# A change to a kernel

A Trainium2 kernel in raw Bass. Each change is traced through the code before it is run; then its result is given, and at the end why.

## The inputs

From the reference program:

~~~python
kernel_name = 'mk_perceiver_d1_seqx_r4_1a2707'
~~~

The reference program's inputs, by name, type and shape:

~~~text
x: float32 [4, 256, 256]
ctx_768: float32 [4, 4096, 192]
L0_xattn_wq: float32 [256, 256]
L0_xattn_bq: float32 [256]
L0_xattn_wk: float32 [256, 192]
L0_xattn_bk: float32 [256]
L0_xattn_wv: float32 [256, 192]
L0_xattn_bv: float32 [256]
L0_xattn_wo: float32 [256, 256]
L0_xattn_bo: float32 [256]
L0_attn_w_qkv: float32 [256, 768]
L0_attn_b_qkv: float32 [768]
L0_attn_w_out: float32 [256, 256]
L0_attn_b_out: float32 [256]
L0_ffn_Wr: float32 [256, 16]
L0_ffn_br: float32 [16]
L0_ffn_W1: float32 [16, 256, 1024]
L0_ffn_b1: float32 [16, 1024]
L0_ffn_W2: float32 [16, 1024, 256]
L0_ffn_b2: float32 [16, 256]
~~~

## The kernel

This version passes the check below. Parts that the changes do not touch are left out, as marked.

~~~python
from contextlib import ExitStack
import numpy as np
import concourse.bass as bass
from concourse import mybir
F32 = mybir.dt.float32
BF16 = mybir.dt.bfloat16
F32R = mybir.dt.float32r
U32 = mybir.dt.uint32
I32 = mybir.dt.int32
ACT = mybir.ActivationFunctionType
ALU = mybir.AluOpType
AX_X = mybir.AxisListType.X
P = 128
BATCH, SEQ, EMB = 4, 256, 256
KV, CTX = 4096, 192
HEADS, HD = 16, 16
TOK = BATCH * SEQ
# ... lines 18 to 24 stand in the diff
KT = KV // P
# ... lines 26 to 35 stand in the diff
HALF = 32
WIN = P + HALF
BANKS, HID, NSEL = 16, 1024, 2
HC = HID // P
SLOT_TILES = NSEL * TOK // P + BANKS - 1
LAST = GROUPS - 1
# ... lines 42 to 48 stand in the diff
EARLY_FROM = 12
S_BANKS = (0, 2)
M_BANKS = (4, 5, 6)
X_BANK, O_BANK = 6, 7
# ... lines 53 to 55 left out
    def up(self):
        self.n += 1
        return self.sem
def side_jobs(n):
    jobs = []
# ... lines 61 to 74 stand in the diff
        jobs.append(("sum", g))
    if at == 10 and 0 <= g < LAST:
        jobs.append(("norm", g))
    b, hg = divmod(g, NG)
# ... lines 79 to 81 left out
S_JOBS = [("k", 0)]
for _n in range(-LEAD, STEPS):
    S_JOBS += ([("s", _n)] if _n >= 0 else []) + side_jobs(_n)
S_NO = {job: n for n, job in enumerate(S_JOBS)}
# ... lines 86 to 92 left out
def v_tiles(j):
    p, i = divmod(j, CH // P)
    return 8 * p + i, 8 * p + CH // P + i
def slot(chunk):
    return (chunk + SLOT_OFF) % SLOTS
# ... lines 98 to 116 left out
class Space:
    def __init__(self, nc, at):
        self.nc, self.at = nc, at
    def tile(self, name, shape, dt=F32):
        n = int(np.prod(shape))
        size = (n * (2 if dt == BF16 else 4) + 31) // 32 * 32
        v = self.nc.alloc_sbuf_tensor_at(name, [P, n], dt, offset=self.at)[:, :]
        self.at += size
        assert self.at <= self.nc.sbuf_usable_end, (name, self.at)
        if len(shape) == 2:
            v = v.rearrange("p (a b) -> p a b", a=shape[0])
        elif len(shape) == 3:
            v = v.rearrange("p (a b c) -> p a b c", a=shape[0], b=shape[1])
        return v
def build(nc, a, out, scratch):
    ctx = ExitStack()
    with ctx:
        def semaphore(name):
            return ctx.enter_context(nc.semaphore(name))
        def semaphores(*names):
            return [semaphore(n) for n in names]
        psum = ctx.enter_context(nc.psum_tensor("psum", [P, 8 * CH], F32))
        def bank(i, n=1):
            return psum[:, i * CH:(i + n) * CH]
        sp_all = Space(nc, (nc.sbuf_base + 31) // 32 * 32)
# ... lines 142 to 147 stand in the diff
        var = sp_all.tile("var", (TT,))
        sq = sp_all.tile("sq", (TT,))
        o_raw = sp_all.tile("o_raw", (SEQ,))
        o_norm = sp_all.tile("o_norm", (NG, SEQ))
        kept = sp_all.at
# ... lines 153 to 163 stand in the diff
        wts = [s1.tile(f"wts{i}", (GH * SEQ,)) for i in range(NW)]
# ... lines 165 to 172 stand in the diff
        orec = s1.tile("orec", (BT, GH))
        inverse = s1.tile("inverse", (SEQ,))
        bk = s1.tile("bk", (NG,))
        bq = s1.tile("bq", (KE,))
# ... lines 177 to 184 stand in the diff
        xn1 = Space(nc, wts_at - TT * EMB * 4).tile("xn1", (TT, EMB))
        s0 = Space(nc, wts_at)
        xT1 = s0.tile("xT1", (KE, TOK))
        qf = s0.tile("qf", (KE, TOK))
# ... lines 189 to 195 left out
        tile_size = s3.tile("tile_size", (TT,))
# ... lines 197 to 203 left out
        before = s3.tile("before", (P,), BF16)
# ... lines 205 to 214 left out
        both = s3.tile("both", (TT, BANKS), BF16)
        earlier = s3.tile("earlier", (TT + 1, BANKS), BF16)
        routed = s3.at
        assert routed <= after_first
        s2 = Space(nc, after_first)
        xn2 = s2.tile("xn2", (TT, EMB))
        xT2 = s2.tile("xT2", (KE, TOK))
        wqkv = s2.tile("wqkv", (KE, 3 * EMB))
        wo2 = s2.tile("wo2", (NG, EMB))
# ... lines 224 to 236 stand in the diff
        wt2 = [s2.tile(f"wt2_{i}", (GH, WIN)) for i in range(3)]
        s2 = Space(nc, after_first - 4 * GH * P * 4)
        wTa = [s2.tile(f"wTa{i}", (GH * P,)) for i in range(2)]
# ... lines 240 to 271 left out
        picked = s4.tile("picked", (2 * TT, EMB))
        dve_seq, pool_seq = semaphores("dve_seq", "pool_seq")
        ld_tok0, ld_tok1, ld_const, ld_wk, ld_wq, ld_w, ld_b, ld_c, ld_kones = semaphores(
# ... lines 275 to 287 stand in the diff
            "pe_lastnorm", "dve_lastnorm", "pe_lastout", "dve_lastx")
        x_free, act_ocopy2, pe_norm2, dve_omul2, dve_norm2, pe_out2 = semaphores(
            "x_free", "act_ocopy2", "pe_norm2", "dve_omul2", "dve_norm2", "pe_out2")
        dve_rows2, pe_early, dve_early, pool_vones2 = semaphores("dve_rows2", "pe_early", "dve_early", "pool_vones2")
        pe_half, dve_mask, pool_mask, pool_edge = semaphores("pe_half", "dve_mask", "pool_mask", "pool_edge")
        pe_s2, dve_s2, dve_nmax, act_w2, pe_ta, pe_tb, act_ta, act_tb, pe_v2 = semaphores(
            "pe_s2", "dve_s2", "dve_nmax", "act_w2", "pe_ta", "pe_tb", "act_ta", "act_tb", "pe_v2")
        dve_rows3, st_rows, pe_t3, act_t3, pe_lg, dve_sub, act_prob, dve_both = semaphores(
            "dve_rows3", "st_rows", "pe_t3", "act_t3", "pe_lg", "dve_sub", "act_prob", "dve_both")
        pool_none, pool_ones, pool_before = semaphores("pool_none", "pool_ones", "pool_before")
        pe_count, pe_rank, dve_owner, dve_atrow, pe_pair, dve_from, dve_to, dve_gate = semaphores(
# ... lines 299 to 301 left out
        pe_x, dve_xT, pe_up, act_h, dve_h, pe_y, dve_y = semaphores(
            "pe_x", "dve_xT", "pe_up", "act_h", "dve_h", "pe_y", "dve_y")
        st_y = [semaphore(f"st_y{i}") for i in range(YRING)]
        pe_gT, dve_gT, pe_b2, dve_b2, dve_out, st_o = semaphores(
# ... lines 306 to 312 stand in the diff
            return S_NO[job] + 1
        def s_bank(job, n=1):
# ... lines 315 to 359 stand in the diff
                    for j in range(BT):
# ... lines 361 to 372 stand in the diff
                bank_pair(job)
                e.wait_ge(dve_rows1, TT)
                for j in range(TT - BT):
                    t = e.transpose(s_bank(job, 2)[:, j * P:(j + 1) * P], xn1[:, BT + j, k * P:(k + 1) * P], identf)
                t.then_inc(pe_s, 1)
            def q_rest(m):
                job, n = ("q", m), (TOK - SEQ) // 2
                bank_pair(job)
                e.wait_ge(act_s, done(("turn1", 1)))
                for half in range(2):
                    for k in range(KE):
                        t = e.matmul(s_bank(job, 2)[:, half * CH:half * CH + n], wq[:, k, m * P:(m + 1) * P],
                                     xT1[:, k, SEQ + half * n:SEQ + (half + 1) * n], start=(k == 0), stop=(k == KE - 1))
                t.then_inc(pe_s, 1)
            def max_pair(m):
# ... lines 388 to 394 stand in the diff
                    e.wait_ge(ld_q[g % 3], q_landed(g))
                    e.wait_ge(pool_qzero, g + 1)
                if m == 0:
                    e.wait_ge(act_q, KE)
                    e.wait_ge(ld_kones, 32)
                if m:
                    e.wait_ge(dve_max, 2 * m - 1)
                for i in range(2):
                    e.matmul(bank(M_BANKS[(2 * m + i) % 3]), queries[g % 3][64 * i:64 * i + STK, hh, qt * P:(qt + 1) * P],
                             keys[64 * i:64 * i + STK, hh, slot(g * NCH + c)], start=True, stop=True).then_inc(pe_max, 1)
# ... lines 405 to 414 stand in the diff
                bank_pair(("s", n))
                if t == 0:
                    e.wait_ge(act_s, done(("neg", g)))
# ... lines 418 to 423 left out
                m.then_inc(pe_s, 1)
            def weigh(n):
                g, t = divmod(n, KT)
                b, hg = divmod(g, NG)
# ... lines 428 to 514 left out
            def early(j):
                dst = bank(M_BANKS[j % 2])
                if j == 0:
                    e.wait_ge(ld_b, 16 * 7)
                    e.wait_ge(dve_max, 2 * STEPS)
# ... lines 520 to 525 left out
                elif j < 6:
                    i = qk_half(0, j - 2, dst)
                else:
# ... lines 529 to 536 stand in the diff
                if 0 <= n < STEPS:
                    scores(n)
                if n + LEAD < STEPS:
# ... lines 540 to 551 left out
            e.wait_ge(act_ocopy, GROUPS)
            e.matmul(bank(X_BANK)[:, 0:SEQ], lsel, o_raw, start=True, stop=True).then_inc(pe_lastnorm, 1)
# ... lines 554 to 567 left out
            def softmax2(u):
                b, hg, qt = u // 8, (u // 2) % 4, u % 2
# ... lines 570 to 581 left out
            def turn2(u):
# ... lines 583 to 594 left out
                for j in range(GH):
                    i = e.matmul(bank(5)[lo:lo + HALF, j * P:(j + 1) * P], wt2[r][:, j, edge_at:edge_at + HALF],
                                 identf, start=True, stop=True)
                i.then_inc(pe_tb, 1)
            def weigh2(u):
                b, hg, qt = u // 8, (u // 2) % 4, u % 2
# ... lines 601 to 688 left out
            def up(j):
                e.wait_ge(ld_w12[j % RING], 48 * (j // RING + 1))
                e.wait_ge(dve_xT, j + 1)
                for hb in range(2):
                    if j > 1:
                        e.wait_ge((act_h, dve_h)[hb], j - 1)
                    for q in range(HC // 2):
                        hc = hb * (HC // 2) + q
                        for k in range(KE):
                            i = e.matmul(bank(2 * (j % 2) + hb)[:, q * P:(q + 1) * P],
                                         w1s[j % RING][:, k, hc * P:(hc + 1) * P], xTt[j % 2][:, k],
                                         start=(k == 0), stop=(k == KE - 1))
                    i.then_inc(pe_up, 1)
# ... lines 702 to 727 left out
            for i in range(TT):
                if i > 1:
                    e.wait_ge(dve_b2, i - 1)
                e.matmul(bank(2 + i % 2)[:, 0:EMB], gT[0:BANKS, i * P:(i + 1) * P], b2[0:BANKS],
# ... lines 732 to 760 stand in the diff
                    t, last = v_tiles(j)
                    if b:
                        e.wait_ge(pe_pv, (b * NG - 1) * KT + last + 1)
# ... lines 764 to 768 left out
                elif kind == "q":
                    n = (TOK - SEQ) // 2
                    i = e.activation(qf[:, job[1], SEQ:].rearrange("p (h t) -> p h t", h=2),
                                     s_bank(job, 2).rearrange("p (h t) -> p h t", h=2)[:, :, 0:n], ACT.Identity,
                                     bias=bq[:, job[1]:job[1] + 1])
# ... lines 774 to 780 stand in the diff
                    i = e.activation(sums, src[:, 0:BT * GH], ACT.Copy)
                elif kind == "norm":
                    if job[1]:
# ... lines 784 to 789 left out
                i.then_inc(act_s, 1)
            def ocopy(g):
                e.wait_ge(pe_pv, (g + 1) * KT)
                if g:
                    e.wait_ge(pool_omul, g)
                e.activation(o_raw, bank(O_BANK)[:, 0:SEQ], ACT.Copy).then_inc(act_ocopy, 1)
            def ocopy2(n):
# ... lines 797 to 799 left out
                else:
                    e.wait_ge(dve_lastnorm, 1)
                e.activation(o_raw, bank(O_BANK)[:, 0:SEQ], ACT.Copy).then_inc(act_ocopy2, 1)
# ... lines 803 to 815 stand in the diff
                if n > KT and n % KT == 1:
                    ocopy(n // KT - 1)
                for job in side_jobs(n):
# ... lines 819 to 828 left out
            def turned(u):
# ... lines 830 to 833 left out
                e.activation(wTa[u % 2], bank(4), ACT.Copy).then_inc(act_ta, 1)
# ... lines 835 to 843 left out
            def probs(part):
                sl = slice(part * TT // 2, (part + 1) * TT // 2)
# ... lines 846 to 861 left out
            for j in range(SLOT_TILES):
# ... lines 863 to 865 left out
                for q in range(HC // 2):
                    i = e.activation(hid[j % 2][:, q], bank(2 * (j % 2))[:, q * P:(q + 1) * P], ACT.Relu,
                                     bias=b1s[j % RING][:, q:q + 1])
# ... lines 869 to 876 left out
        def _(e):
            own = Tally(dve_seq)
            def statistics(tiles):
                sl = slice(tiles[0], tiles[-1] + 1)
# ... lines 881 to 887 left out
            def root(tiles):
                sl = slice(tiles[0], tiles[-1] + 1)
# ... lines 890 to 892 left out
                for _ in range(3):
# ... lines 894 to 899 left out
                    e.wait_ge(dve_seq, own.n)
                    e.tensor_tensor(r, r, s, ALU.mult).then_inc(own.up(), 1)
            def apply(xn, tiles, done):
                e.wait_ge(dve_seq, own.n)
                for i in tiles:
                    e.tensor_scalar(xn[:, i], x[:, i], mv[:, i, 0:1], rstd[:, i:i + 1],
                                    ALU.subtract, ALU.mult).then_inc(done, 1)
            def max_one(m, i):
# ... lines 908 to 911 left out
                hq = (2 * i + hh) * 2 + qt
                e.wait_ge(pe_max, n + 1)
                e.reduce_max(part_max[g % 2][:, hq, c:c + 1], bank(M_BANKS[n % 3]), AX_X).then_inc(dve_max, 1)
            def max_end(g):
                e.wait_ge(dve_max, 2 * KT * (g + 1))
                e.tensor_reduce(neg_max, part_max[g % 2], AX_X, ALU.max, negate=True).then_inc(own.up(), 1)
# ... lines 918 to 927 stand in the diff
                if g:
                    e.wait_ge(pe_s, done(("norm", g - 1)))
                e.reciprocal(orec.rearrange("p t h -> p (t h)"), sums).then_inc(dve_orec, 1)
            def last_norm():
                e.wait_ge(pe_s, done(("out", BATCH - 2)))
                e.wait_ge(pe_lastnorm, 1)
                e.reciprocal(o_norm[:, NG - 1], bank(X_BANK)[:, 0:SEQ]).then_inc(x_free, 1)
                e.wait_ge(x_free, X_NO["norm"] + 1)
                e.tensor_tensor(o_norm[:, NG - 1], o_raw, o_norm[:, NG - 1], ALU.mult).then_inc(own.up(), 1)
                e.wait_ge(dve_seq, own.n)
                e.tensor_scalar_add(o_norm[:, NG - 1], o_norm[:, NG - 1], bv[:, NG - 1:NG]).then_inc(dve_lastnorm, 1)
            def norm2(n):
                b, hg = divmod(n, NG)
# ... lines 941 to 950 left out
            def add_out2(b):
                rows = x[:, b * BT:(b + 1) * BT]
# ... lines 953 to 963 left out
            def qk_half(half, m, src, done):
                to = (q2 if m < KE else k2)[:, m % KE, half * CH:(half + 1) * CH]
# ... lines 966 to 969 left out
            def early(j):
                src = bank(M_BANKS[j % 2])
# ... lines 972 to 992 left out
            for n in range(-LEAD, STEPS):
# ... lines 994 to 1001 left out
                if n == LAST * KT + 1:
                    first = range((BATCH - 1) * BT)
# ... lines 1004 to 1018 left out
            def softmax2(u):
                r, qt = u % 3, u % 2
                src = bank(2 * (u % 2), 2).rearrange("p (h w) -> p h w", h=GH)[:, :, 0:WIN]
# ... lines 1022 to 1038 left out
            def subtract(part):
                sl = slice(part * TT // 2, (part + 1) * TT // 2)
# ... lines 1041 to 1045 left out
            def choose(part):
                some, nt = range(part * TT // 2, (part + 1) * TT // 2), TT // 2
                sl = slice(some[0], some[-1] + 1)
# ... lines 1049 to 1130 left out
            src = tiles
            for n, d in enumerate((1, 2, 4, 8)):
# ... lines 1133 to 1136 left out
                src = dst
# ... lines 1138 to 1217 left out
            for i in range(TT):
                e.wait_ge(pe_b2, i + 1)
                e.tensor_tensor(x[:, i], bank(2 + i % 2)[:, 0:EMB], x[:, i], ALU.add).then_inc(dve_b2, 1)
# ... lines 1221 to 1226 left out
                                               ALU.mult, ALU.add).then_inc(dve_out, 1)
                        e.wait_ge(dve_out, 2 * i + c + 1)
        @block.gpsimd
        def _(e):
# ... lines 1231 to 1252 stand in the diff
                    e.wait_ge(pe_s, done(("s", (g - 2) * KT - 1)))
                    e.wait_ge(pool_low, len([j for j in S_JOBS[:S_NO["s", (g - 2) * KT + 1] + 1] if j[0] == "k"]))
# ... lines 1255 to 1261 stand in the diff
                        i.then_inc(pool_qzero, 1)
                e.wait_ge(pool_seq, own.n)
                e.wait_ge(pool_qzero, g + 1)
            def norm(g):
                b, hg = divmod(g, NG)
                if b:
                    e.wait_ge(pe_s, done(("out", b - 1)))
                e.wait_ge(act_s, done(("norm", g)))
                e.tensor_tensor(o_norm[:, hg], o_raw, inverse, ALU.mult).then_inc(pool_omul, 1)
                e.wait_ge(pool_omul, g + 1)
                e.tensor_scalar_add(o_norm[:, hg], o_norm[:, hg], bv[:, hg:hg + 1]).then_inc(pool_norm, 1)
            def add_out(b):
                e.wait_ge(act_s, done(("out", b)))
                rows = x[:, b * BT:(b + 1) * BT]
                e.tensor_tensor(rows, rows, otmp, ALU.add).then_inc(pool_xadd, 1)
            def add_bias(tiles, bias):
                for i in tiles:
                    e.tensor_tensor(x[:, i], x[:, i], bias, ALU.add).then_inc(pool_bias, 1)
            e.memset(key_low.bitcast(F32), 1.0).then_inc(pool_ones1, 1)
# ... lines 1281 to 1288 stand in the diff
                for job in side_jobs(n):
# ... lines 1290 to 1296 stand in the diff
                        add_bias(range(TT), bo_bc)
                    elif job[0] == "norm":
                        norm(job[1])
# ... lines 1300 to 1305 left out
            e.wait_ge(pe_s, S_NO["s", LAST * KT])
            e.memset(vals2.rearrange("p t (h w) -> p t h w", w=VW)[:, :, :, HD], 1.0).then_inc(pool_vones2, 1)
            e.wait_ge(ld_b, 16 * 7)
            e.wait_ge(dve_rows2, (BATCH - 1) * BT)
# ... lines 1310 to 1325 left out
            def load_rows(j):
                if j >= XRING:
                    e.wait_ge(pe_x, j - XRING + 1)
                e.indirect_dma_start(xin[j % XRING], None, scratch["rows_x"],
                                     bass.IndirectOffsetOnAxis(ap=from_row[:, j:j + 1], axis=0)).then_inc(
# ... lines 1331 to 1340 left out
            for s in range(SLOT_TILES + 2):
                if s + 3 < SLOT_TILES:
                    load_rows(s + 3)
                if s >= 2:
# ... lines 1345 to 1379 stand in the diff
            e.dma_start(bq, a["bq"]).then_inc(ld_wq, 16)
# ... lines 1381 to 1393 stand in the diff
                        scatter_k(job[1])
                        b, at = divmod(job[1], NG * 2)
                        if at >= (NG - 1) * 2 and b + 1 < BATCH:
# ... lines 1397 to 1405 stand in the diff
                             (bv2, "b_v"), (wo2, "w_out")):
                e.dma_start(dst, a[src]).then_inc(ld_b, 16)
            e.wait_ge(pe_pv, STEPS)
            for dst, src in ((wr, "Wr"), (br, "br"), (b2[0:BANKS], "b2"), (bank_no, "bank_no"),
                             (tile_size, "tile_size"), (tile_no, "tile_no"), (tile_start, "tile_start"),
                             (row_no, "row_no"), (pair_high, "pair_high"), (pair_low, "pair_low"),
                             (spare_no, "spare_no"), (before_f, "before")):
                e.dma_start(dst, a[src]).then_inc(ld_c, 16)
            for part in range(2):
                sl = slice(part * TT // 2, (part + 1) * TT // 2)
                e.wait_ge(dve_rows3, (part + 1) * TT // 2)
                e.dma_start(scratch["rows_x"].rearrange("(p i) e -> p i e", i=TT)[:, sl], xn3[:, sl]).then_inc(st_rows, 16)
# ... lines 1418 to 1438 left out
            e.wait_ge(st_o, 16 * BATCH)
def layouts(i):
    f = np.float32
    def rows(w, k, p=P):
        return np.ascontiguousarray(w.reshape(k, p, -1).transpose(1, 0, 2))
    def by_head(w):
        w = w.reshape(NG, GH, HD, -1)
        o = np.zeros((NG, GH, 32, w.shape[-1]), f)
        o[:, :, :HD] = w
        return np.ascontiguousarray(o.reshape(NG, P, -1).transpose(1, 0, 2))
# ... lines 1449 to 1455 stand in the diff
    j = np.arange(WIN)[None, None, :]
    t = np.arange(2)[None, :, None]
    dist = np.abs(P * t + q - ((SEQ - WIN) * t + j))
# ... lines 1459 to 1469 stand in the diff
        "woT": by_head(i["L0_xattn_wo"].T),
        "bq": np.ascontiguousarray(by_pair(i["L0_xattn_bq"]).reshape(KE, P).T),
        "bk": np.ascontiguousarray(np.tile(by_pair(i["L0_xattn_bk"]).reshape(NG, 64).T, (2, 1))),
# ... lines 1473 to 1490 left out
        "tile_size": spread(P * np.arange(TT, dtype=f)),
# ... lines 1492 to 1514 left out
~~~

## The check

Each version is built for the chip and then run in the instruction-level simulator with its race detector on. The run must end, and the outputs must be finite and agree with the reference within bounds. A version can fail by a data race, a semaphore race, a deadlock, NaN or inf, wrong values, a read of memory that it has not written, or a refusal by the build. The simulator fills memory that was never written with NaN and refuses most reads of bytes that still belong to an earlier tile.

## Change 1, to the kernel above

~~~diff
--- before.py
+++ after.py
@@ -18,7 +18,7 @@
 TT = TOK // P
 BT = SEQ // P
 KE = EMB // P
-REST = CTX - P
+CB = CTX // 64
 GH = 4
 GROUPS = BATCH * HEADS // GH
 NG = HEADS // GH
@@ -26,10 +26,10 @@
 CH = 512
 NCH = KV // CH
 VW = HD + 1
-STK = 50
-K_AT, Q_AT = (0, HD, 2 * HD + 2), (0, HD, 2 * HD + 2)
+NEG, NP = 2 * HD, 3
+STK = 3 * HD + NP
+K_AT, Q_AT = (0, HD, NEG + NP), (0, HD, NEG + NP)
 K_PART, Q_PART = (0, 0, 1), (0, 1, 0)
-NEG = 2 * HD
 QSCALE = 1.0 / HD ** 0.5
 EPS = 1e-5
 ROOT_BITS = float(0x5F3759DF)
@@ -42,7 +42,7 @@
 UNITS = BATCH * NG * 2
 RING, XRING, YRING = 6, 5, 3
 STEPS = GROUPS * KT
-LEAD, K_LEAD = 40, 16
+LEAD, K_LEAD = 36, 16
 QUADS = GROUPS * NCH // 4
 SLOTS, SLOT_OFF = 18, 6
 NW = 4
@@ -61,14 +61,15 @@
     f, at = divmod(n + LEAD + K_LEAD, 4 * CH // P)
     if at == 0 and 1 <= f < QUADS:
         jobs.append(("k", f))
-    if -LEAD < n < -LEAD + 8 and n % 2:
-        jobs.append((("turn1", "q")[(n + LEAD) // 4], (n + LEAD) % 4 // 2))
+    k, at = divmod(n + 30, 4)
+    if at == 0 and 0 <= k < 4:
+        jobs.append((("turn1", "q")[k // 2], k % 2))
     b, at = divmod(n + KT, NG * KT)
-    j, even = divmod(at - (1 if b == 0 else 7), 2)
-    if b < BATCH and even == 0 and 0 <= j < KT // 2:
+    j, off = divmod(at - (1 if b == 0 else 7), 2 if b == 0 else 3)
+    if b < BATCH and off == 0 and 0 <= j < KT // 2:
         jobs.append(("v", b, j))
     g, at = divmod(n + KT, KT)
-    if at == KT - 4 and 0 <= g < GROUPS:
+    if at == KT - 3 and 0 <= g < GROUPS:
         jobs.append(("neg", g))
     g, at = divmod(n - KT, KT)
     if at == 4 and 0 <= g < LAST:
@@ -142,6 +143,7 @@
         x = sp_all.tile("x", (TT, EMB))
         identf = sp_all.tile("identf", (P,))
         lsel = sp_all.tile("lsel", (P,))
+        identb = sp_all.tile("identb", (P,), BF16)
         stats = sp_all.tile("stats", (TT, 6))
         mv = sp_all.tile("mv", (TT, 2))
         rstd = sp_all.tile("rstd", (TT,))
@@ -153,11 +155,10 @@
         s1 = Space(nc, kept)
         keys = s1.tile("keys", (2, SLOTS, CH), F32R)
         after_first = kept + (SLOTS + NCH) * CH * 4
-        ctx_in = s1.tile("ctx_in", (KV,))
-        ctx_rest = s1.tile("ctx_rest", (KV // 2,))
-        key_f = s1.tile("key_f", (2, CH))
+        ctx_in = s1.tile("ctx_in", (CB, KV // 2))
         key_high = s1.tile("key_high", (2, CH), F32R)
         key_low = s1.tile("key_low", (2, CH), F32R)
+        key_f = key_low.bitcast(F32)
         after_k = s1.at
         vals = s1.tile("vals", (KT, HEADS * VW))
         wts_at = s1.at
@@ -165,8 +166,8 @@
         queries = [s1.tile(f"queries{i}", (2, SEQ), F32R) for i in range(3)]
         query_high = s1.tile("query_high", (KE, TOK), F32R)
         query_low = s1.tile("query_low", (KE, TOK), F32R)
-        wk = s1.tile("wk", (2, EMB))
-        wv = s1.tile("wv", (2, EMB))
+        wk = s1.tile("wk", (CB, EMB))
+        wv = s1.tile("wv", (CB, EMB))
         wq_at = s1.at
         wq = s1.tile("wq", (KE, EMB))
         sums = s1.tile("sums", (BT * GH,))
@@ -177,8 +178,8 @@
         bo_bc = s1.tile("bo_bc", (EMB,))
         part_max = [s1.tile(f"part_max{i}", (GH * 2, NCH)) for i in range(2)]
         neg_max = s1.tile("neg_max", (GH * 2,))
-        neg_high = s1.tile("neg_high", (GH * 2,), F32R)
-        neg_parts = s1.tile("neg_parts", (GH * 2, 2))
+        neg_rest = s1.tile("neg_rest", (GH * 2,))
+        neg_parts = s1.tile("neg_parts", (GH * 2, NP), BF16)
         wo = s1.tile("wo", (NG, EMB))
         bv = s1.tile("bv", (NG,))
         otmp = Space(nc, wq_at).tile("otmp", (BT, EMB))
@@ -224,13 +225,15 @@
         bqkv = s2.tile("bqkv", (2 * KE,))
         bv2 = s2.tile("bv2", (NG,))
         bo2 = s2.tile("bo2", (EMB,))
-        wmask = s2.tile("wmask", (2, WIN))
-        hmask = s2.tile("hmask", (P // HD,))
         q2 = s2.tile("q2", (KE, TOK))
         k2 = s2.tile("k2", (KE, TOK))
         vals2 = s2.tile("vals2", (TT, HEADS * VW))
         assert s2.at <= after_k, (s2.at, after_k)
         s2 = Space(nc, s2.at)
+        s2_low = Space(nc, max(routed, kept + NCH * CH * 4))
+        wmask = s2_low.tile("wmask", (2, WIN))
+        hmask = s2_low.tile("hmask", (P // HD,))
+        assert s2_low.at <= kept + SLOTS * CH * 4
         qm = s2.tile("qm", (HEADS, TOK))
         biased = [s2.tile(f"biased{i}", (GH, WIN)) for i in range(3)]
         nmax = [s2.tile(f"nmax{i}", (GH,)) for i in range(3)]
@@ -275,13 +278,15 @@
             "ld_tok0", "ld_tok1", "ld_const", "ld_wk", "ld_wq", "ld_w", "ld_b", "ld_c", "ld_kones")
         ld_ctx = [semaphore(f"ld_ctx{c}") for c in range(NCH // 2)]
         ld_k = [semaphore(f"ld_k{i}") for i in range(4)]
+        ld_first, pe_first, act_first, pool_firsth, pool_firstl, pool_identb = semaphores(
+            "ld_first", "pe_first", "act_first", "pool_firsth", "pool_firstl", "pool_identb")
         ld_q = [semaphore(f"ld_q{i}") for i in range(3)]
         dve_ozero, dve_rows1, pe_turn1, act_turn1, pe_q, act_q, pool_qh, pool_q, pool_bias = semaphores(
             "dve_ozero", "dve_rows1", "pe_turn1", "act_turn1", "pe_q", "act_q", "pool_qh", "pool_q",
             "pool_bias")
         pool_ones1, pool_vones, pool_qzero = semaphores("pool_ones1", "pool_vones", "pool_qzero")
         pe_s, act_s, pool_high, pool_low = semaphores("pe_s", "act_s", "pool_high", "pool_low")
-        pe_max, dve_max, dve_negh, dve_negp = semaphores("pe_max", "dve_max", "dve_negh", "dve_negp")
+        pe_max, dve_max, dve_negp = semaphores("pe_max", "dve_max", "dve_negp")
         pe_pv, act_ocopy, dve_orec, pool_omul, pool_norm, pool_xadd = semaphores(
             "pe_pv", "act_ocopy", "dve_orec", "pool_omul", "pool_norm", "pool_xadd")
         pe_lastnorm, dve_lastnorm, pe_lastout, dve_lastx = semaphores(
@@ -306,7 +311,7 @@
             "pe_gT", "dve_gT", "pe_b2", "dve_b2", "dve_out", "st_o")
         ld_y = [semaphore(f"ld_y{b}") for b in range(BATCH)]
         def k_landed(f):
-            return 16 * 12 * (f // 4 + 1)
+            return 16 * 12 * (f // 4 + 1) - (16 * 6 if f % 4 == 0 else 0)
         def q_landed(g):
             return 16 * 6 * (g // 3 + 1)
         def done(job):
@@ -315,45 +320,53 @@
             return bank(S_BANKS[S_NO[job] % 2], n)
         def y_stored(i, upto):
             return 16 * len(range(i, upto, YRING))
+        def load_q(e, g):
+            b, hg = divmod(g, NG)
+            if g > 2:
+                e.wait_ge(pe_s, done(("s", (g - 2) * KT - 1)))
+            e.wait_ge(pool_q, KE + 1 if b else hg // 2 + 1)
+            for s in range(3):
+                for i in range(2):
+                    at = hg % 2 * 64 + i * 32
+                    src = (query_high, query_low)[Q_PART[s]][at:at + 32, hg // 2, b * SEQ:(b + 1) * SEQ]
+                    e.dma_start(queries[g % 3][64 * i + Q_AT[s]:64 * i + Q_AT[s] + HD].bitcast(F32),
+                                src.bitcast(F32)).then_inc(ld_q[g % 3], 16)
         block = ctx.enter_context(nc.Block())
         @block.tensor
         def _(e):
             def bank_pair(job):
                 if S_NO[job] > 1:
                     e.wait_ge(act_s, S_NO[job] - 1)
-            def keys_of(f):
+            def keys_of(f, part=None):
                 g, c = f // 2, f % 2 * 4
-                bank_pair(("k", f))
-                for i in range(2):
-                    e.wait_ge(ld_ctx[c // 2 + i], 32 * (g // NG + 1))
-                w = wk[:, :, g % NG * 64:(g % NG + 1) * 64]
-                for odd in range(2):
-                    for i in range(2):
-                        at = (c + 2 * i + odd) * CH
-                        e.matmul(bank(S_BANKS[S_NO["k", f] % 2] + odd)[64 * i:64 * i + 64], w[:, 0], ctx_in[:, at:at + CH],
-                                 start=True, stop=False)
-                for i in range(2):
-                    for odd in range(2):
-                        at = (c // 2 + i) * CH
-                        t = e.matmul(bank(S_BANKS[S_NO["k", f] % 2] + odd)[64 * i:64 * i + 64],
-                                     w[64 * odd:64 * odd + REST, 1], ctx_rest[64 * odd:64 * odd + REST, at:at + CH],
-                                     start=False, stop=True)
-                t.then_inc(pe_s, 1)
+                if part is None:
+                    bank_pair(("k", f))
+                pairs = range(2) if part is None else (part,)
+                for i in pairs:
+                    e.wait_ge(ld_ctx[c // 2 + i], 16 * (g // NG + 1))
+                for r in range(CB):
+                    for i in pairs:
+                        for odd in range(2):
+                            rows, at = slice(64 * odd, 64 * odd + 64), (c // 2 + i) * CH
+                            t = e.matmul(bank(S_BANKS[S_NO["k", f] % 2] + odd)[64 * i:64 * i + 64],
+                                         wk[rows, r, g % NG * 64:g % NG * 64 + 64], ctx_in[rows, r, at:at + CH],
+                                         start=(r == 0), stop=(r == CB - 1))
+                t.then_inc(pe_first if part == 0 else pe_s, 1)
             def values_of(b, j):
                 bank_pair(("v", b, j))
                 if b == 0 and j == 0:
                     e.wait_ge(ld_w, 16 * 5)
                 p = j // (CH // P)
-                e.wait_ge(ld_ctx[p], 32 * (b + 1))
+                e.wait_ge(ld_ctx[p], 16 * (b + 1))
                 first = S_BANKS[S_NO["v", b, j] % 2]
-                for odd, t in enumerate(v_tiles(j)):
-                    e.matmul(bank(first + odd)[:, 0:EMB], ctx_in[:, t * P:(t + 1) * P], wv[:, 0], start=True, stop=False)
                 at = p * CH + j % (CH // P) * P
-                for odd in range(2):
-                    m = e.matmul(bank(first + odd)[:, 0:EMB], ctx_rest[64 * odd:64 * odd + REST, at:at + P],
-                                 wv[64 * odd:64 * odd + REST, 1], start=False, stop=True)
+                for r in range(CB):
+                    for odd in range(2):
+                        rows = slice(64 * odd, 64 * odd + 64)
+                        m = e.matmul(bank(first + odd)[:, 0:EMB], ctx_in[rows, r, at:at + P], wv[rows, r],
+                                     start=(r == 0), stop=(r == CB - 1))
                 m.then_inc(pe_s, 1)
-            def first_queries():
+            def first_rows():
                 e.wait_ge(ld_const, 16)
                 e.wait_ge(dve_rows1, BT)
                 for k in range(KE):
@@ -361,12 +374,13 @@
                         t = e.transpose(bank(M_BANKS[0])[:, (k * BT + j) * P:(k * BT + j + 1) * P],
                                         xn1[:, j, k * P:(k + 1) * P], identf)
                 t.then_inc(pe_turn1, 1)
-                e.wait_ge(ld_wq, 32)
-                e.wait_ge(act_turn1, 1)
-                for m in range(KE):
-                    for k in range(KE):
-                        t = e.matmul(bank(M_BANKS[1])[:, m * SEQ:(m + 1) * SEQ], wq[:, k, m * P:(m + 1) * P],
-                                     xT1[:, k, 0:SEQ], start=(k == 0), stop=(k == KE - 1))
+            def first_queries(m):
+                if m == 0:
+                    e.wait_ge(ld_wq, 32)
+                    e.wait_ge(act_turn1, 1)
+                for k in range(KE):
+                    t = e.matmul(bank(M_BANKS[1])[:, m * SEQ:(m + 1) * SEQ], wq[:, k, m * P:(m + 1) * P],
+                                 xT1[:, k, 0:SEQ], start=(k == 0), stop=(k == KE - 1))
                 t.then_inc(pe_q, 1)
             def turn_rows(k):
                 job = ("turn1", k)
@@ -388,7 +402,9 @@
                 g, u = divmod(m, KT)
                 c, j = divmod(u, GH)
                 hh, qt = divmod(j, 2)
-                if u % 16 == 0:
+                if m == 0:
+                    e.wait_ge(ld_first, 16 * 6)
+                elif m == 8 or m % 16 == 0:
                     f = m // 16
                     e.wait_ge(ld_k[f % 4], k_landed(f))
                 if u == 0:
@@ -405,10 +421,12 @@
             def neg_rows(g):
                 bank_pair(("neg", g))
                 e.wait_ge(dve_negp, g + 1)
+                if g == 0:
+                    e.wait_ge(pool_identb, 1)
                 for hq in range(GH * 2):
                     i, at = divmod(hq, GH)
-                    t = e.matmul(s_bank(("neg", g))[64 * i + NEG:64 * i + NEG + 2, at * P:(at + 1) * P],
-                                 neg_parts[:, hq], identf, start=True, stop=True)
+                    t = e.matmul(s_bank(("neg", g))[64 * i + NEG:64 * i + NEG + NP, at * P:(at + 1) * P],
+                                 neg_parts[:, hq], identb, start=True, stop=True)
                 t.then_inc(pe_s, 1)
             def scores(n):
                 g, t = divmod(n, KT)
@@ -529,8 +547,11 @@
                     i = v_tile2(j - 6, dst)
                 i.then_inc(pe_early, 1)
             e.wait_ge(ld_wk, 32)
-            first_queries()
-            keys_of(0)
+            keys_of(0, 0)
+            first_rows()
+            first_queries(0)
+            keys_of(0, 1)
+            first_queries(1)
             done_early = 0
             for n in range(-LEAD, STEPS + 2):
                 jobs = side_jobs(n) if n < STEPS else []
@@ -732,29 +753,35 @@
                          start=True, stop=True).then_inc(pe_b2, 1)
         @block.scalar
         def _(e):
-            def first_queries():
+            def first_rows():
                 e.wait_ge(pe_turn1, 1)
                 e.activation(xT1[:, :, 0:SEQ], bank(M_BANKS[0]).rearrange("p (k t) -> p k t", k=KE), ACT.Copy).then_inc(
                     act_turn1, 1)
-                e.wait_ge(pe_q, 1)
-                for m in range(KE):
-                    e.activation(qf[:, m, 0:SEQ], bank(M_BANKS[1])[:, m * SEQ:(m + 1) * SEQ], ACT.Identity,
-                                 bias=bq[:, m:m + 1]).then_inc(act_q, 1)
+            def first_queries(m):
+                e.wait_ge(pe_q, m + 1)
+                e.activation(qf[:, m, 0:SEQ], bank(M_BANKS[1])[:, m * SEQ:(m + 1) * SEQ], ACT.Identity,
+                             bias=bq[:, m:m + 1]).then_inc(act_q, 1)
+            def first_keys(part):
+                rows = slice(64 * part, 64 * part + 64)
+                e.wait_ge((pe_first, pe_s)[part], 1)
+                e.activation(key_f[rows].rearrange("p c k -> p (c k)"), s_bank(("k", 0), 2)[rows], ACT.Identity,
+                             bias=bk[rows, 0:1]).then_inc((act_first, act_s)[part], 1)
             def empty(job):
                 kind, src = job[0], s_bank(job)
                 e.wait_ge(pe_s, done(job))
                 if kind == "s":
                     n = job[1]
                     if n == 0:
-                        e.wait_ge(pool_q, 2)
+                        e.wait_ge(pool_q, KE + 1)
                     if n >= NW:
                         e.wait_ge(pe_pv, n - NW + 1)
                     i = e.activation(wts[n % NW], s_bank(job, 2), ACT.Exp, scale=QSCALE)
                 elif kind == "k":
                     f = job[1]
                     hg = f // 2 % NG
-                    if f:
-                        e.wait_ge(pool_low, f)
+                    if f == 1:
+                        e.wait_ge(ld_first, 16 * 6)
+                    e.wait_ge(ld_k[(f - 1) % 4], k_landed(f - 1))
                     i = e.activation(key_f.rearrange("p c k -> p (c k)"), s_bank(job, 2), ACT.Identity, bias=bk[:, hg:hg + 1])
                 elif kind == "v":
                     b, j = job[1:]
@@ -774,7 +801,7 @@
                 elif kind == "neg":
                     q = queries[job[1] % 3]
                     for at in (NEG, 64 + NEG):
-                        i = e.activation(q[at:at + 2].rearrange("p h t -> p (h t)"), src[at:at + 2], ACT.Copy)
+                        i = e.activation(q[at:at + NP].rearrange("p h t -> p (h t)"), src[at:at + NP], ACT.Copy)
                 elif kind == "sum":
                     if job[1]:
                         e.wait_ge(dve_orec, job[1])
@@ -803,13 +830,17 @@
             for dst, src in ((wk, "wkT"), (bk, "bk")):
                 e.dma_start(dst, a[src]).then_inc(ld_wk, 16)
             for p in range(NCH // 2):
-                two, one = slice(2 * p * CH, 2 * (p + 1) * CH), slice(p * CH, (p + 1) * CH)
-                e.dma_start(ctx_in[:, two], a["ctxT"][0, :, two]).then_inc(ld_ctx[p], 16)
-                e.dma_start(ctx_rest[:, one], a["ctx_rest"][0, :, one]).then_inc(ld_ctx[p], 16)
+                sl = slice(p * CH, (p + 1) * CH)
+                e.dma_start(ctx_in[:, :, sl], a["ctxT"][0, :, :, sl]).then_inc(ld_ctx[p], 16)
+            e.wait_ge(ld_wk, 32)
+            e.wait_ge(ld_kones, 32)
+            first_keys(0)
+            first_rows()
             e.wait_ge(ld_wq, 32)
-            first_queries()
-            e.wait_ge(ld_wk, 32)
-            empty(("k", 0))
+            first_queries(0)
+            load_q(e, 0)
+            first_keys(1)
+            first_queries(1)
             for n in range(-LEAD, STEPS):
                 if n >= 0:
                     empty(("s", n))
@@ -918,10 +949,13 @@
                 if g:
                     e.wait_ge(pe_s, done(("neg", g - 1)))
                 e.wait_ge(dve_seq, own.n)
-                e.tensor_copy(neg_high, neg_max).then_inc(dve_negh, 1)
-                e.wait_ge(dve_negh, g + 1)
-                e.tensor_copy(neg_parts[:, :, 0], neg_high.bitcast(F32)).then_inc(own.up(), 1)
-                e.tensor_tensor(neg_parts[:, :, 1], neg_max, neg_high.bitcast(F32), ALU.subtract).then_inc(dve_negp, 1)
+                e.tensor_copy(neg_parts[:, :, 0], neg_max).then_inc(own.up(), 1)
+                e.wait_ge(dve_seq, own.n)
+                e.tensor_tensor(neg_rest, neg_max, neg_parts[:, :, 0], ALU.subtract).then_inc(own.up(), 1)
+                e.wait_ge(dve_seq, own.n)
+                e.tensor_copy(neg_parts[:, :, 1], neg_rest).then_inc(own.up(), 1)
+                e.wait_ge(dve_seq, own.n)
+                e.tensor_tensor(neg_parts[:, :, 2], neg_rest, neg_parts[:, :, 1], ALU.subtract).then_inc(dve_negp, 1)
                 e.wait_ge(dve_negp, g + 1)
             def reciprocals(g):
                 e.wait_ge(act_s, done(("sum", g)))
@@ -1231,22 +1265,21 @@
             own = Tally(pool_seq)
             def split_keys(f):
                 e.wait_ge(act_s, done(("k", f)))
-                if f:
-                    e.wait_ge(ld_k[(f - 1) % 4], k_landed(f - 1))
+                e.wait_ge(ld_k[(f - 1) % 4], k_landed(f - 1))
                 e.tensor_copy(key_high, key_f).then_inc(pool_high, 1)
                 e.wait_ge(pool_high, f + 1)
-                if f == 0:
-                    e.wait_ge(ld_kones, 32)
                 e.tensor_tensor(key_low, key_f, key_high.bitcast(F32), ALU.subtract).then_inc(pool_low, 1)
-            def split_queries(part):
-                sl = slice(0, SEQ) if part == 0 else slice(SEQ, TOK)
-                if part:
-                    e.wait_ge(act_s, done(("q", KE - 1)))
-                else:
-                    e.wait_ge(act_q, KE)
-                e.tensor_copy(query_high[:, :, sl], qf[:, :, sl]).then_inc(pool_qh, 1)
-                e.wait_ge(pool_qh, part + 1)
-                e.tensor_tensor(query_low[:, :, sl], qf[:, :, sl], query_high[:, :, sl].bitcast(F32),
+            def split_first(part):
+                rows = slice(64 * part, 64 * part + 64)
+                high, low = ((pool_firsth, pool_firstl), (pool_high, pool_low))[part]
+                e.wait_ge((act_first, act_s)[part], 1)
+                e.tensor_copy(key_high[rows], key_f[rows]).then_inc(high, 1)
+                e.wait_ge(high, 1)
+                e.tensor_tensor(key_low[rows], key_f[rows], key_high[rows].bitcast(F32), ALU.subtract).then_inc(low, 1)
+            def split_queries(m, sl, n):
+                e.tensor_copy(query_high[:, m, sl], qf[:, m, sl]).then_inc(pool_qh, 1)
+                e.wait_ge(pool_qh, n + 1)
+                e.tensor_tensor(query_low[:, m, sl], qf[:, m, sl], query_high[:, m, sl].bitcast(F32),
                                 ALU.subtract).then_inc(pool_q, 1)
             def clear_neg(g):
                 if g > 2:
@@ -1255,7 +1288,7 @@
                     e.wait_ge(pool_norm, g - 3)
                     e.wait_ge(pool_xadd, (g - 3) // NG)
                 for at in (NEG, 64 + NEG):
-                    i = e.memset(queries[g % 3][at:at + 2].bitcast(F32), 0.0)
+                    i = e.memset(queries[g % 3][at:at + NP].bitcast(F32), 0.0)
                     if at == NEG:
                         i.then_inc(own.up(), 1)
                     else:
@@ -1281,8 +1314,14 @@
             e.wait_ge(pool_ones1, 1)
             for g in range(3):
                 clear_neg(g)
-            split_queries(0)
-            split_keys(0)
+            e.wait_ge(ld_const, 16)
+            e.tensor_copy(identb, identf).then_inc(pool_identb, 1)
+            split_first(0)
+            e.wait_ge(act_q, 1)
+            split_queries(0, slice(0, SEQ), 0)
+            split_first(1)
+            e.wait_ge(act_q, KE)
+            split_queries(1, slice(0, SEQ), 1)
             ones_in = vals.rearrange("p t (h w) -> p t h w", w=VW)[:, :, :, HD]
             e.memset(ones_in[:, 0:KT - TT], 1.0).then_inc(pool_vones, 1)
             for n in range(-LEAD, STEPS):
@@ -1290,7 +1329,8 @@
                     if job[0] == "k":
                         split_keys(job[1])
                     elif job == ("q", KE - 1):
-                        split_queries(1)
+                        e.wait_ge(act_s, done(("q", KE - 1)))
+                        split_queries(slice(0, KE), slice(SEQ, TOK), KE)
                         e.memset(ones_in[:, KT - TT:], 1.0).then_inc(pool_vones, 1)
                         e.wait_ge(ld_w, 16 * 5)
                         e.wait_ge(dve_rows1, TT)
@@ -1345,35 +1385,25 @@
                     store_rows(s - 2)
         @block.sync
         def _(e):
-            def load_q(g):
-                b, hg = divmod(g, NG)
-                if g > 2:
-                    e.wait_ge(pe_s, done(("s", (g - 2) * KT - 1)))
-                e.wait_ge(pool_q, 2 if b else 1)
-                for s in range(3):
-                    for i in range(2):
-                        at = hg % 2 * 64 + i * 32
-                        src = (query_high, query_low)[Q_PART[s]][at:at + 32, hg // 2, b * SEQ:(b + 1) * SEQ]
-                        e.dma_start(queries[g % 3][64 * i + Q_AT[s]:64 * i + Q_AT[s] + HD].bitcast(F32),
-                                    src.bitcast(F32)).then_inc(ld_q[g % 3], 16)
+            def scatter_pair(f, c, part, landed):
+                to = slot(4 * f + 2 * c)
+                for i in range(2):
+                    src = (key_high, key_low)[part][64 * c + 32 * i:64 * c + 32 * i + 32]
+                    for s in range(3):
+                        if K_PART[s] == part:
+                            at = 64 * i + K_AT[s]
+                            e.dma_start(keys[at:at + HD, :, to:to + 2].bitcast(F32), src.bitcast(F32)).then_inc(landed, 16)
             def scatter_k(f):
                 if 4 * f + 4 > SLOTS:
                     e.wait_ge(pe_s, done(("s", (4 * f + 4 - SLOTS) * (CH // P) - 1)))
                 for part in range(2):
                     e.wait_ge((pool_high, pool_low)[part], f + 1)
                     for c in range(2):
-                        to = slot(4 * f + 2 * c)
-                        for i in range(2):
-                            src = (key_high, key_low)[part][64 * c + 32 * i:64 * c + 32 * i + 32]
-                            for s in range(3):
-                                if K_PART[s] == part:
-                                    at = 64 * i + K_AT[s]
-                                    e.dma_start(keys[at:at + HD, :, to:to + 2].bitcast(F32), src.bitcast(F32)).then_inc(ld_k[f % 4], 16)
+                        scatter_pair(f, c, part, ld_k[f % 4])
             def load_ctx(b, p):
-                two, one = slice(2 * p * CH, 2 * (p + 1) * CH), slice(p * CH, (p + 1) * CH)
+                sl = slice(p * CH, (p + 1) * CH)
                 e.wait_ge(pe_s, done(("k", (NG * b - 1) * 2 + p // 2)))
-                e.dma_start(ctx_in[:, two], a["ctxT"][b, :, two]).then_inc(ld_ctx[p], 16)
-                e.dma_start(ctx_rest[:, one], a["ctx_rest"][b, :, one]).then_inc(ld_ctx[p], 16)
+                e.dma_start(ctx_in[:, :, sl], a["ctxT"][b, :, :, sl]).then_inc(ld_ctx[p], 16)
             e.dma_start(x[:, 0:BT], a["x"][:, 0:BT]).then_inc(ld_tok0, 16)
             e.dma_start(identf, a["identf"]).then_inc(ld_const, 16)
             e.dma_start(wq, a["wqT"]).then_inc(ld_wq, 16)
@@ -1381,13 +1411,17 @@
             e.dma_start(x[:, BT:], a["x"][:, BT:]).then_inc(ld_tok1, 16)
             e.wait_ge(pool_ones1, 1)
             for at in (NEG, 64 + NEG):
-                e.dma_start(keys[at:at + 2].rearrange("r h s k -> r (h s k)").bitcast(F32),
-                            key_low[0:2 * SLOTS].bitcast(F32)).then_inc(ld_kones, 16)
+                e.dma_start(keys[at:at + NP].rearrange("r h s k -> r (h s k)").bitcast(F32),
+                            key_low[0:NP * SLOTS].bitcast(F32)).then_inc(ld_kones, 16)
+            for part in range(2):
+                e.wait_ge((pool_firsth, pool_firstl)[part], 1)
+                scatter_pair(0, 0, part, ld_first)
             for dst, src in ((wv, "wvT"), (lsel, "lsel"), (wo, "woT"), (bv, "bv"), (bo_bc, "bo")):
                 e.dma_start(dst, a[src]).then_inc(ld_w, 16)
-            load_q(0)
-            scatter_k(0)
-            load_q(1)
+            for part in range(2):
+                e.wait_ge((pool_high, pool_low)[part], 1)
+                scatter_pair(0, 1, part, ld_k[0])
+            load_q(e, 1)
             for n in range(-LEAD, STEPS):
                 for job in side_jobs(n - 2):
                     if job[0] == "k":
@@ -1397,9 +1431,9 @@
                             for i in range(2):
                                 load_ctx(b + 1, at % 2 * 2 + i)
                     elif job == ("q", KE - 1):
-                        load_q(2)
+                        load_q(e, 2)
                 if n >= 0 and n % KT == 1 and 3 <= n // KT + 2 < GROUPS:
-                    load_q(n // KT + 2)
+                    load_q(e, n // KT + 2)
             e.wait_ge(pe_s, S_NO["s", LAST * KT])
             e.wait_ge(pe_max, 2 * STEPS)
             for dst, src in ((wqkv, "w_qkv"), (bqkv, "b_qk"), (bo2, "b_out"), (hmask, "hmask"), (wmask, "wmask"),
@@ -1449,7 +1483,7 @@
     def by_pair(w):
         return np.ascontiguousarray(w.reshape(NG, 2, 2, HD, -1).swapaxes(2, 3)).reshape(w.shape)
     def of_ctx(w):
-        return np.ascontiguousarray(np.stack([w[:P], np.concatenate([w[P:], w[P:]])], axis=1))
+        return np.ascontiguousarray(np.tile(w.reshape(CB, 64, -1).transpose(1, 0, 2), (2, 1, 1)))
     def spread(v):
         return np.ascontiguousarray(np.broadcast_to(v, (P,) + v.shape))
     q = np.arange(P)[:, None, None]
@@ -1459,11 +1493,10 @@
     p = np.arange(P)
     bqkv = i["L0_attn_b_qkv"]
     ctx = i["ctx_768"].transpose(0, 2, 1)
-    rest = ctx[:, P:].reshape(BATCH, REST, NCH // 2, 2, CH)
+    halves = ctx.reshape(BATCH, CB, 64, NCH // 2, 2, CH).transpose(0, 4, 2, 1, 3, 5)
     return {
         "x": rows(i["x"].reshape(TOK, EMB), TT),
-        "ctxT": np.ascontiguousarray(ctx[:, :P]),
-        "ctx_rest": np.ascontiguousarray(rest.transpose(0, 3, 1, 2, 4)).reshape(BATCH, P, KV // 2),
+        "ctxT": np.ascontiguousarray(halves).reshape(BATCH, P, CB, KV // 2),
         "wqT": rows(by_pair(i["L0_xattn_wq"]).T, KE),
         "wkT": of_ctx(by_pair(i["L0_xattn_wk"]).T),
         "wvT": of_ctx(i["L0_xattn_wv"].T),
~~~

### Trace

1. The hunks in order.
 - Constants: CB=3. NEG=32, NP=3, STK=51. K_AT=Q_AT=(0,16,35). LEAD 40→36.
 - `side_jobs`: turn1/q at n=-30,-26,-22,-18. v every 3 steps for b≥1. neg at KT-3.
 - SBUF: `identb`, `ctx_in` (3,2048), `key_f` aliased to `key_low`, `wk`/`wv` (3,256), `neg_rest`, BF16 `neg_parts`, `wmask`/`hmask` moved to `s2_low`.
 - Semaphores: ld_first, pe_first, act_first, pool_firsth, pool_firstl and pool_identb added; dve_negh removed; `k_landed` changed.
 - `load_q` shared by ACT and SP.
 - PE: keys and values in 64-row pieces, first keys and queries in halves, `neg_rows` in bf16.
 - ACT: halves, new waits for k. DVE: three-part split. Pool: `split_first`, `split_queries(m, sl, n)`. SP: `scatter_pair`. Host: layouts.

2. Schedule. k f runs at n=16f-52, so f=1 is at -36, the first trip. v(0,j) is at -31+2j, last -1. For b≥1, v j is at offset 7+3j in the window starting at 128b-32. Is an old value tile still in use? j=0 writes tiles 0 and 4 at offset 7; j=8 writes 16 and 20 at 31; j=15 writes 27 and 31 at 52. Each waits `pe_pv` for `last + 1` of the old group. The new batch reads tile 27 at offset 59, tile 16 at 48 and tile 8 at 40 (j=4 is at 19). Every write is queued on ACT before the exp of its reading step.

3. Can context be overwritten before the last v? Batch b's last v is at 128b+20. The reload waits for k 8b+6, at 128b+44, and `pe_s` counts in job order. It closes.

4. Key ring. `scatter_k(f)` waits for scores 16f-57, earlier than its job at 16f-52, and max for its chunks starts at m=16f, n=16f-36. ACT's new wait on `ld_k[(f - 1) % 4]` needs scatter f-1, which needs scores 16f-73. No cycle.

5. Counts. One pair scatter is 4 high plus 2 low DMAs, 96. ld_first reaches 96; ld_k[0] reaches 96 at f=0 and 288 at f=4, as `k_landed` says (192·2-96). f=1 gives 192. m=0..7 read chunks 0 and 1, covered by ld_first; m=8 waits for ld_k[0]. `pool_q` reaches 1, 2, 3 with `pool_qh` waits of 1, 2, 3; load_q waits for 1 for hg 0,1, for 2 for hg 2,3 and for 3 when b>0.

6. `key_f` alias. Does ACT overwrite the ones that SP copies? The copy reads key_low[0:54]: 54·1024=55296=3·18432. ACT executes `e.wait_ge(ld_kones, 32)` before `first_keys(0)`. For f=1 ACT waits for ld_first 96 and ld_k[0] 96, so both halves of key_high and key_low have been read; the Trainium skill's DMA page says that only the full count means landed, and these are full counts. Pool's in-place subtract waits for the high copy.

7. Start-up cycle? PE runs keys part 0, rows, queries 0, keys part 1, queries 1. ACT runs keys 0, rows, queries 0, load_q(0) (pool_q 1), keys 1, queries 1. Pool needs act_first, act_q 1, act_s 1, act_q 2 in that order. SP needs pool_firsth, pool_firstl, pool_high, pool_low. Each is produced before its waiter's next dependency, so none blocks. act_q ends at 2 for `max_pair(0)`.

8. PSUM for keys. Part 1 writes partitions 64–127 of banks 0 and 1, and ACT's read of part 0 is of 0–63: different quadrants. In `keys_of` and `values_of` rows 0–63 always feed the first bank and rows 64–127 the second, so different row tiles never meet in a bank. start at r==0 clears only the written quadrants.

9. PSUM for queries. `first_queries(0)` on PE fills bank 5 columns 0:256 and raises pe_q to 1; ACT then reads them. PE's `first_queries(1)` writes columns 256:512 of bank 5, all quadrants. Is there a wait on act_q? The body has waits only under `if m == 0`. Nothing orders ACT's read with PE's second write. The bytes are disjoint, but the Trainium skill's PSUM page warns that a same-bank, same-quadrant overlap in time is a collision even on disjoint columns. Between them PE runs keys part 1, six fp32 matmuls of 512 columns; ACT's read covers 256 columns and begins on pe_q 1, since ACT has already finished `first_rows`, on which PE waited. An actual overlap would need ACT to be held back, for example by ld_wq, which PE also waited for. So it is unordered, yet far apart in time. start=True for m=1 clears bits, not m=0's data.

10. Neg rows. DVE writes three bf16 parts, each step behind dve_seq. `neg_parts[:, hq]` [128,3] and identb are both bf16, with fp32 output at partitions 32 and 96. identb is written by Pool after ld_const, and PE waits for pool_identb. ACT copies three rows from partitions 32/96 into `queries`. Group g's max ends at n=32g-5 and neg is at 32g-3, so zeros are in place for max and parts for scores. Three 8-bit parts carry about 24 bits.

11. Space past kept: keys 73728 + ctx 24576 + two key tiles 8192 = 106496 = after_k. s2: 53248+32768+6144+4096+64+1024+8704=106048, 448 bytes under the assert. qm ends at 171584, biased at 180800, nmax at 180896, wt2 at 190112; part_max starts at 190592. biased and nmax now touch wk (180224 on), whose last PE read precedes the second attention on PE. The whole s1 layout shrinks by 1792 bytes.

12. wmask starts at kept+16384 or higher, slot 8 of plane 0. Group 15's chunks 120–127 sit in slots 0–7, and the loads wait for pe_max 2*STEPS and for every job before scores LAST*KT. `routed` is built in left-out lines, so that maximum cannot be formed; it is asserted.

13. Overlays. xn1 covers vals from the middle of tile 24; the first such v is j=12 at n=-7, after turn1 at -26. wts over xT1/qf: exp 0 waits for pool_q 3, after which qf is free, and its pe_s wait covers the q jobs' xT1 reads.

14. Host layouts. `of_ctx` gives 64 rows × 3, duplicated; `halves` gives (odd,64) rows × 3 × 2048. Chunk c+2i+odd sits at column (c//2+i)·512 in half odd, as `keys_of` reads; tile 8p+i sits at p·512+i·128, as `values_of` reads. ld_ctx gets 16 per batch, matching 16·(b+1).

15. Weighing. Counts, slots, aliases and layouts close. The one open access is bank 5 in step 9: disjoint columns, no semaphore, separated by the key matmuls. It is the riskiest new access; `keys_of(0, 1)` between the two calls keeps it apart in time but does not order it. If the check demands order by bank, it fails as a data race. With no shared bytes and no likely overlap, a pass is somewhat more likely. For the alias, the riskiest byte reuse, the closing line is `e.wait_ge(ld_kones, 32)` on ACT.

Verdict before the run: it passes the check (chance of passing: 58 in 100).

### Result

The version failed with a data race.

~~~text
PsumBankConflict: PSUM bank conflict (core 0): Activation READ(psum) and the earlier PE WRITE(psum) both use PSUM bank 5, partitions 0-31, and nothing orders them: the earlier instruction is PE instruction #20 and engine Activation is only synchronized with PE instructions through #12.
Prior Instruction I-233 :  PE Matmult out=[dt.float32@psum_set+2816:[[4096, 128], [1, 256]]] in=[dt.float32@xT1_92_set+1024:[[2048, 128], [1, 256]], dt.float32@wq_76_set+384:[[512, 128], [1, 128]]] start_tensor_calc=False stop_tensor_calc=True tile_size=(128, 128) tile_position=(0, 0)  update:S[pe_q]++1
Current Instruction I-10690 : ACT Activation wait:S[pe_q]>=1 out=[dt.float32@qf_93_set:[[2048, 128], [1, 256]]] in=[dt.float32@psum_set+2560:[[4096, 128], [1, 256]], dt.float32@bq_81_set:[[2, 128], [1, 1]], 1, 0] func=ActivationFunctionType.Identity  update:S[act_q]++1
~~~

## Trying a fix

Step 9 found it: PE #20 is the last matmul of `first_queries(1)`, at psum+2816, bank 5 columns 256:512; Activation reads psum+2560 after only `pe_q` 1, PE #12. The second call must wait for `act_q` 1. Other printed start-up pairs differ in bank or quadrant, or are ordered by a wait.

~~~diff
--- before.py
+++ after.py
@@ -379,4 +379,6 @@
                     e.wait_ge(ld_wq, 32)
                     e.wait_ge(act_turn1, 1)
+                else:
+                    e.wait_ge(act_q, m)
                 for k in range(KE):
                     t = e.matmul(bank(M_BANKS[1])[:, m * SEQ:(m + 1) * SEQ], wq[:, k, m * P:(m + 1) * P],
~~~

PE now starts `first_queries(1)` only after ACT has read columns 0:256 of bank 5. ACT raises `act_q` to 1 from `pe_q` 1 and needs nothing later from PE, so no cycle arises, and no count or space changes. The remaining risk is a second fault hidden by the early stop, in the `key_f` alias, the low placement of `wmask`, or left-out lines. A pass is likelier than not. Chance of passing: 73 in 100.

The patched version failed with a data race.

~~~text
RaceCondition: Serialization hazard (Pool instruction with Q7 core 0 reading SBUF partitions 64-79 then Pool instruction with Q7 core 4 reading SBUF partitions 64-79): the earlier instruction is Pool instruction #19 and engine Pool is only synchronized with Pool instructions through #18 when the current instruction issues; two Q7 cores both reading, or both writing, the same 16 SBUF partitions at the same time can corrupt data and hang the Pool engine (seen on trn2 hardware). Make the Pool engine wait for the earlier instruction's completion before it issues the current one.
Earlier instruction:
I-16806 :  PL TensorTensor wait:S[pool_high]>=1 out=[dt.float32r@key_low_63_set+65536:[[1024, 64], [1, 1024]]] in=[dt.float32@key_low_63_set+65536:[[1024, 64], [1, 1024]], dt.float32@key_high_62_set+65536:[[1024, 64], [1, 1024]]] op=AluOpType.subtract  update:S[pool_low]++1
Current instruction:
[cut]
~~~

### A second try, on top of the first

The bank 5 race is gone; a fault that it hid now shows. The earlier instruction, Pool #19, is the subtract of `split_first(1)`, on partitions 64-127. Cores are counted from start partition 64, so core 0 reads 64-79. The current instruction is cut. Its core 4 on 64-79 fits the next printed one, the full-height `tensor_copy` of `split_queries(1, slice(0, SEQ), 1)`. Between them stands only `e.wait_ge(act_q, KE)`, which ACT can raise without `pool_low`, so Pool is known complete through #18 only. The change brought this with its 64-row `split_first`. A repair must wait for the subtract's own semaphore; the end of `split_first` covers whatever follows. Entering `split_first(1)` is safe: `act_s` 1 follows `load_q(e, 0)`, which waited for `pool_q` 1. `clear_neg` already ends with waits.

~~~diff
--- before.py
+++ after.py
@@ -1279,4 +1279,5 @@
                 e.wait_ge(high, 1)
                 e.tensor_tensor(key_low[rows], key_f[rows], key_high[rows].bitcast(F32), ALU.subtract).then_inc(low, 1)
+                e.wait_ge(low, 1)
             def split_queries(m, sl, n):
                 e.tensor_copy(query_high[:, m, sl], qf[:, m, sl]).then_inc(pool_qh, 1)
~~~

Pool now knows its subtract complete before any full-height instruction, so core 4 cannot meet core 0 on partitions 64-79. Each wait is on Pool's own previous instruction and counts 1, and later `pool_low` increments follow it, so neither a deadlock nor a semaphore race arises. Steady-state Pool work is full height or already fenced. The danger left is a further hidden fault in the second attention's overlays or in left-out lines; a pass remains likelier. Chance of passing: 72 in 100.

The patched version passed the check.

The run confirms both waits together; the patched version was not run on a chip. They cure both faults. PE's second query fill can no longer overlap ACT's read of the first. `e.wait_ge(low, 1)` is needed after part 1 only. "The second call must wait for `act_q` 1" is too strong: a free bank would also do. "A repair must wait for the subtract's own semaphore" is too strong as well: any wait that proves the subtract complete would do, and so would a full-height split of the keys. "Steady-state Pool work is full height or already fenced" partly guesses at left-out lines.

## Why change 1 failed

The Trainium skill's PSUM page gives the first rule: accesses by two engines to one bank and quadrant need an order, whatever the columns. In the passing kernel every m was written before the single `pe_q` increment that ACT awaited.

Consecutive Pool instructions are no barrier between cores, so where two Pool instructions both read, or both write, shared partitions but start at different ones, the later needs a wait that proves the earlier complete, or an explicit drain before it. Before the change the key and query splits were all full height, so each core kept its partitions.

Chip: a real overlap in the bank would raise PSUM_COLLISION and can spoil the read. Six matmuls of 512 columns stand between the two fills in PE's order, so whether it strikes is unclear (not run). The Q7 hazard is real on trn2.

The trace in hindsight. Step 9 found the exact pair, wrote "Nothing orders ACT's read with PE's second write", and then let "far apart in time" outweigh it. Step 15 assumed that disjoint columns might satisfy the race detector. The PSUM page it cited says to guard by bank × quadrant, not by address, and a detector of missing order does not look at distance in time. That finding should have carried the verdict.

No step asked which Q7 core serves which partitions in `split_first(1)`. Step 7 listed Pool's waits for `act_q` and `act_s` only as a question of deadlock; asking which of them also proves Pool's own last subtract complete would have shown the second fault.

Step 11 also miscounts. WIN is P + HALF = 160, so each `biased` tile is 2560 bytes, not 3072: `biased` ends at 179264, `nmax` at 179360, `wt2` at 187040. It is `wt2`, not `biased` or `nmax`, that reaches `wk` at 180224, and also `wv` and the first 672 bytes of `wq` and `otmp`, which start at 186368. The step asked about `wk` only, not about `wv`, `wq` or `otmp`; the patched version passed with that layout. Its 1792 bytes are how far the end of the layout moves down: the `s1` tiles shrink by 2048 bytes, and `identb`, placed before them, adds 256.

To carry over. When one fill of a PSUM bank is split into two fills with separate increments, check that the reader of the first part is ordered with the writer of the second by semaphore wherever the two share a quadrant. Disjoint columns and work in between do not provide that order. When a Pool instruction is split by partitions, check that a wait that proves its completion, or an explicit drain, stands before any later one that starts at another partition, wherever both read, or both write, shared partitions.
